# A change to a kernel

A Trainium2 kernel in raw Bass. Each change is traced through the code before it is run; then its result is given, and at the end why.

## The inputs

From the reference program:

~~~python
kernel_name = 'mk_macaron_d1_jaxref_r8_19df3a'
~~~

The reference program's inputs, by name, type and shape:

~~~text
L0_attn_x: float32 [2, 1024, 256]
L0_attn_Wq: float32 [256, 256]
L0_attn_Wk: float32 [256, 256]
L0_attn_Wv: float32 [256, 256]
L0_attn_Wo: float32 [256, 256]
L0_attn_Wg1: float32 [256, 16]
L0_attn_Wg2: float32 [16, 256]
L0_attn_norm_weight: float32 [256]
L0_ffn_gate_weight: float32 [32, 256]
L0_ffn_w1: float32 [32, 128, 256]
L0_ffn_w2: float32 [32, 256, 128]
L0_ffn_w3: float32 [32, 128, 256]
L0_ffn_sw1: float32 [256, 256]
L0_ffn_sw2: float32 [256, 256]
L0_ffn_sw3: float32 [256, 256]
~~~

## The kernel

This version passes the check below. Parts that the changes do not touch are left out, as marked.

~~~python
import numpy as np
import concourse.bass as bass
from concourse import mybir
from contextlib import ExitStack
F32 = mybir.dt.float32
F16 = mybir.dt.float16
I32 = mybir.dt.int32
ALU = mybir.AluOpType
ACT = mybir.ActivationFunctionType
AX = mybir.AxisListType
P = 128
B, N, H = 2, 1024, 256
T = B * N
NT = T // P
KC = H // P
E, I = 32, 128
# ... lines 17 to 21 left out
CH = N // P
# ... lines 23 to 32 left out
def constant_layout():
    parts = [("ident", P), ("before", P), ("iota", P), ("token", NT), ("rank0", NT), ("block", P),
             ("head", HC), ("decay_k", HEADS), ("decay_c", KC), ("decay_q", KC * P), ("cos", CH * HD), ("sin", CH * HD), ("decay", HEADS * P)]
# ... lines 36 to 46 left out
def hold(eng, sem, value, held):
    wait(eng, sem, value)
    eng.sem_inc(held, 1)
class Chain:
# ... lines 51 to 56 left out
    def loop(self, turns, steps, body, start=0):
        before = self.n
        with self.eng.Fori(start, start + turns) as it:
            self.n, self.k = it * steps + (before - start * steps), 0
            body(it)
            assert self.k == steps, (self.k, steps)
        self.n = before + turns * steps
def program(nc, x_in, w13_in, w2_in, gate_in, sw13_in, sw2_in, wqkv_in, wg2_in, wo_in, nw_in,
            const_in, out, table, y_table):
    ctx = ExitStack()
    with ctx:
# ... lines 68 to 97 left out
        s_held = sem("s_held")
# ... lines 99 to 121 left out
        def statistics(dve, ch, i, st, mv, s_var):
            ch(nc.vector.bn_stats(st[:, :], x[:, bass.ds(i * H, H)]))
            dve.sem_inc(s_held, 1)
            nc.vector.bn_aggr(mv, st[:, :]).then_inc(s_var, 1)
        def inverse_root(chp, out, value, width, eps, ready):
            chp(nc.gpsimd.tensor_tensor(out, value, eps, ALU.add))
# ... lines 128 to 143 left out
        def route(f, sem, slots, combine, group):
            with ExitStack() as mem:
# ... lines 146 to 183 left out
                with nc.Block() as block:
# ... lines 185 to 205 left out
                    def _(pool):
# ... lines 207 to 216 left out
                        for it in range(T // TB):
# ... lines 218 to 220 left out
                            for u in range(4):
                                i = it * 4 + u
                                wait(pool, s_yc, i + 1)
                                nc.gpsimd.tensor_tensor(x[:, i * H:(i + 1) * H], x[:, i * H:(i + 1) * H],
                                                        ys[u % 2][:, :], ALU.add).then_inc(s_xa, 1)
# ... lines 226 to 270 left out
                    def _(dve):
# ... lines 272 to 291 left out
                        nc.vector.tensor_copy(before16[:, :], c("before"))
# ... lines 293 to 302 left out
                        ch(nc.vector.tensor_reduce(red[:, :], v3(sc[:, :], E), AX.X, ALU.add))
                        ch(nc.vector.reciprocal(red[:, :], red[:, :]))
                        ch(nc.vector.tensor_tensor(v3(sc[:, :], E), v3(sc[:, :], E), wide(red[:, :], E), ALU.mult))
                        def scales():
                            wait(dve, s_sum, 1)
                            ch(nc.vector.tensor_reduce(total[:, :], bPos[:, 0:NG], AX.X, ALU.add))
                            ch(nc.vector.tensor_scalar(exponent[:, :], total[:, :].bitcast(I32), 24, None,
                                                       ALU.arith_shift_right))
                            nc.vector.tensor_scalar(w_scale[:, :], exponent[:, :], -2.0 ** 23, 204 * 2.0 ** 23,
                                                    ALU.mult, ALU.add).then_inc(s_scale, 1)
                            ch(nc.vector.tensor_scalar(h_scale[:, :], exponent[:, :], 2.0 ** 23, 39 * 2.0 ** 23,
                                                       ALU.mult, ALU.add))
# ... lines 315 to 320 left out
                        def choose(mask, val, n, k):
                            v, m, a, b = v3(val, n), v3(mask, n), t1[:, 0:NT * n], t2[:, 0:NT * n]
# ... lines 323 to 328 left out
                            ch(nc.vector.tensor_reduce(red[:, :], m, AX.X, ALU.add))
                            ch(nc.vector.tensor_tensor_scan(b, ones[:, 0:NT * n], a, 0.0, ALU.mult, ALU.add))
                            ch(nc.vector.tensor_reduce(red2[:, :], v3(a, n), AX.X, ALU.add))
                            ch(nc.vector.tensor_tensor(red2[:, :], v3(b, n)[:, :, n - 1], red2[:, :], ALU.subtract))
                            ch(nc.vector.tensor_tensor(red2[:, :], red2[:, :], red[:, :], ALU.subtract))
                            ch(nc.vector.tensor_scalar(red2[:, :], red2[:, :], float(k), None, ALU.add))
                            ch(nc.vector.tensor_tensor(v3(b, n), v3(b, n), wide(red2[:, :], n), ALU.is_le))
                            ch(nc.vector.tensor_tensor(a, a, b, ALU.mult))
                            ch(nc.vector.tensor_tensor(mask, mask, a, ALU.add))
# ... lines 338 to 341 left out
                        ch(nc.vector.tensor_scalar(start[:, :], bPos[:, G16:G16 + NG], float(P - 1), None, ALU.add))
# ... lines 343 to 345 left out
                        ch(nc.vector.tensor_tensor_scan(end[:, :], ones[:, 0:NG], start[:, :], 0.0, ALU.mult, ALU.add))
                        ch(nc.vector.tensor_tensor(start[:, :], end[:, :], start[:, :], ALU.subtract))
                        ch(nc.vector.tensor_scalar(start[:, :], start[:, :], float(P), None, ALU.mult))
                        ch(nc.vector.tensor_tensor(v3(slot[:, :], NG), v3(bPos[:, 0:G16], NG),
                                                   start[:, :].unsqueeze(1).broadcast_to([P, NT, NG]), ALU.add))
                        ch(nc.vector.tensor_tensor_scan(t1[:, 0:G16], ones[:, 0:G16], gm[:, :], 0.0, ALU.mult, ALU.add))
                        ch(nc.vector.tensor_tensor(v3(t1[:, 0:G16], NG), v3(t1[:, 0:G16], NG),
                                                   wide(c("rank0"), NG), ALU.subtract))
                        for k in range(TOPG):
# ... lines 355 to 357 left out
                            ch(nc.vector.tensor_reduce(v3(slot3[:, :], TOPG)[:, :, k], v3(t2[:, 0:G16], NG),
                                                       AX.X, ALU.add))
# ... lines 360 to 394 left out
                        ch(nc.vector.tensor_reduce(t1[:, 0:ST], cm, AX.X, ALU.add))
# ... lines 396 to 400 left out
                        ch(nc.vector.tensor_reduce(red[:, :], v3(wts[:, :], E), AX.X, ALU.add))
                        ch(nc.vector.tensor_scalar(red[:, :], red[:, :], 1e-20, None, ALU.add))
# ... lines 403 to 499 left out
        def experts(f, sem, slots, group):
            with ExitStack() as mem:
# ... lines 502 to 518 left out
                with nc.Block() as block:
                    @block.gpsimd
                    def _(pool):
                        with pool.Fori(0, ST // (2 * R)) as it:
                            for w in range(2):
# ... lines 524 to 526 left out
                                for u in range(R):
                                    hold(pool, s_free, it * 2 * R + w * R + u + 1, s_held)
# ... lines 529 to 533 left out
                    def _(pe):
# ... lines 535 to 572 left out
                        def step(t, u, q, mid=True, out=True, ahead=True):
                            if ahead:
                                transpose_in(t + 1, (u + 1) % R, q + (u == R - 1))
                            up(t, u)
                            if mid:
                                transpose_mid(t - 1, u - 1)
                            if out:
                                down(t - 2, u - 2)
                        transpose_in(0, 0, 0)
                        wait(pe, s_big, SHIFT * 16)
                        for t in range(R):
                            step(t, t, 0, t > 0, t > 1)
                        with pe.Fori(1, ST // R - 1) as it:
                            for u in range(R):
                                step(it * R + u, u, it)
                        for u in range(R):
                            step(ST - R + u, u, ST // R - 1, ahead=(u < R - 1))
# ... lines 590 to 593 left out
                    def _(act):
# ... lines 595 to 599 left out
                        def step(t, u, yq, out=True, tile=True, ahead=True):
                            if tile and ahead:
                                copy_in(t + 1, u + 1)
                            if tile:
                                wait(act, s_h, t + 1)
                                wait(act, s_g, t + 1)
                                nc.scalar.activation(s1[u % 2][:, :], bH1[u % 2][:, :], ACT.Silu,
                                                     scale=h_scale[:, :].bitcast(F32)).then_inc(s_s, 1)
                            if out:
                                wait(act, s_yp, t - 1)
                                wait(act, s_yst[(u - 2) % R], yq * 16 + 16)
                                nc.scalar.copy(y[(u - 2) % R][:, :], bY[:, 0:H]).then_inc(s_y, 1)
                        copy_in(0, 0)
                        for t in range(R):
                            step(t, t, 0, t > 1)
                        with act.Fori(1, ST // R - 1) as it:
                            for u in range(R):
                                step(it * R + u, u, it - (u < 2))
                        for u in range(R):
                            step(ST - R + u, u, ST // R - 1 - (u < 2), ahead=u < R - 1)
                        step(ST, 0, ST // R - 1, tile=False)
                        step(ST + 1, 1, ST // R - 1, tile=False)
                    @block.vector
                    def _(dve):
# ... lines 624 to 648 left out
                        def step(t, u, ahead=True, mid=True):
                            if ahead:
                                low_in(t + 1, u + 1)
                            product(t, u)
                            if mid:
                                copy_mid(t - 1, u - 1)
                        low_in(0, 0)
                        for t in range(R):
                            step(t, t, mid=t > 0)
                        with dve.Fori(1, ST // R - 1) as it:
                            for u in range(R):
                                step(it * R + u, u)
                        for u in range(R):
                            step(ST - R + u, u, ahead=u < R - 1)
# ... lines 663 to 665 left out
                        for u in range(R):
                            sp.sem_inc(s_yst[u], 16)
                        with sp.Fori(0, ST // R) as it:
                            for u in range(R):
                                wait(sp, s_y, it * R + u + 2)
                                sp.dma_start(y_table[bass.ds((it * R + u) * P, P), :], y[u][:, :]
                                             ).then_inc(s_yst[u], 16)
                        for u in range(R):
                            wait(sp, s_yst[u], ST // R * 16 + 16)
        def gather_back(combine):
            f = 1
            def sem(name):
                return ctx.enter_context(nc.semaphore(name))
            with ExitStack() as mem:
                rows = [mem.enter_context(nc.sbuf_tensor(f"back{u}_{f}", [P, H], F32)) for u in range(2 * TOPG)]
                window = [mem.enter_context(nc.sbuf_tensor(f"bwin{u}_{f}", [P, TOPG], I32)) for u in range(2)]
                s_win, s_add, s_out = sem("b_win"), sem("b_add"), sem("s_out")
                s_rows = [sem(f"b_rows{u}") for u in range(2)]
                with nc.Block() as block:
                    @block.gpsimd
                    def _(pool):
                        with pool.Fori(0, NT // 2) as it:
                            for u in range(2):
                                wait(pool, s_add, it * 2 + u + 1)
                                nc.gpsimd.tensor_copy(window[u][:, :], combine[:, bass.ds((it * 2 + u) * TOPG, TOPG)]
                                                      ).then_inc(s_win, 1)
                                hold(pool, s_win, it * 2 + u + 1, s_held)
                                for k in range(TOPG):
                                    pool.indirect_dma_start(
                                        out=rows[u * TOPG + k][:, :], out_offset=None, in_=y_table,
                                        in_offset=bass.IndirectOffsetOnAxis(ap=window[u][:, k:k + 1], axis=0)
                                    ).then_inc(s_rows[u], 16)
                    @block.vector
                    def _(dve):
                        dve.sem_inc(s_add, 2)
                        def body(it):
                            for u in range(2):
                                xs = x[:, bass.ds((it * 2 + u) * H, H)]
                                wait(dve, s_rows[u], (it + 1) * TOPG * 16)
                                for k in range(TOPG):
                                    ch(nc.vector.tensor_tensor(xs, xs, rows[u * TOPG + k][:, :], ALU.add))
                                dve.sem_inc(s_add, 1)
                        ch.loop(NT // 2, 2 * TOPG, body)
                    @block.sync
                    def _(sp):
                        with sp.Fori(0, NT) as i:
                            wait(sp, s_add, i + 3)
                            sp.dma_start(out[bass.ds(i * P, P), :], x[:, bass.ds(i * H, H)]).then_inc(s_out, 16)
                        wait(sp, s_out, NT * 16)
        def attention(combine):
            with ExitStack() as mem:
                def sb(name, shape, dt=F32):
                    return mem.enter_context(nc.sbuf_tensor(f"{name}_a", shape, dt))
                def pair(name, width, rows=P):
                    return [sb(f"{name}{b}", [rows, width]) for b in range(B)]
                def sem(name):
                    return ctx.enter_context(nc.semaphore(f"a_{name}"))
                st2, mv2, rstd2 = pair("st2_", 6), pair("mv2_", 2), pair("rstd2_", 1)
                st, mv, rstd, window = pair("st", 6), pair("mv", 2), pair("rstd", 1), [
                    mem.enter_context(nc.sbuf_tensor(f"awin{b}", [P, TOPG], I32)) for b in range(B)]
                back = [pair(f"back{k}_", H) for k in range(TOPG)]
                xn, xt, sig, v, g1 = pair("xn", H), pair("xt", H), sb("sig", [P, 2 * H]), pair("v", H), sb("g1", [HEADS, P])
                xg, qk, swap, rot, kd = pair("xg", H), pair("qk", 2 * H), pair("swap", 2 * H), pair("rot", 2 * H), pair("kd", H)
                qT, kT, qd, qx = pair("qT", H), pair("kT", H), pair("qd", H), sb("qx", [P, HEADS * P])
                score, state, outer = pair("score", HEADS * P), pair("state", H), sb("outer", [P, H])
                ms, rs, oT = pair("ms", HEADS), pair("rs", HEADS), pair("oT", H)
                s_var, s_rstd, s_var2, s_rstd2 = (sem(n) for n in ("var", "rstd", "var2", "rstd2"))
                s_win, s_add = sem("win"), sem("add")
                s_back = [sem(f"back{b}") for b in range(B)]
                (xn_ok, tx_ok, xt_ok, proj_ok, pv_ok, sig_ok, v_ok, qx_ok, gate_ok, sg_ok, qk_ok, cos_ok, swap_ok, rot_ok, kd_ok, tt_ok,
                 qt_ok, qd_ok, sp_ok, sm_ok, o_ok, u_ok, ms_ok, rs_ok, xg_ok, ot_ok, oa_ok, wo_ok, xa_ok) = (
                    sem(n) for n in ("xn tx xt proj pv sig v qx gate sg qk cos swap rot kd tt qt qd sp sm o u ms rs xg ot "
                                     "oa wo xa").split())
                bXT, bQK, bV, bGate, bTT, bS, bO = bank[0], bank[1], bank[2], bank[3], bank[4], bank[5:7], bank[7]
                def heads(ap):
                    return ap.rearrange("p (h d) -> p h d", d=HD)
                HEADS_AT = (0, 2, 1, 3)
                def run(stages, loop):
                    def step(n, b):
                        for stage, ahead in stages:
# ... lines 746 to 755 stand in the diff
                    def _(pe):
                        def loop(first, end, body):
                            with pe.Fori(first, end) as n:
                                body(n)
                        for s, k in ((tx_ok, 2), (proj_ok, 2), (pv_ok, 2), (gate_ok, 2), (tt_ok, 2), (o_ok, 2), (ot_ok, 2), (wo_ok, 2)):
                            pe.sem_inc(s, k)
                        def transpose_x(n, b, j):
                            wait(pe, xn_ok, j + 1)
                            wait(pe, xt_ok, j + 1)
                            wait(pe, oa_ok, j + 1)
                            for k in range(KC):
                                last = nc.tensor.transpose(bXT[:, k * P:(k + 1) * P], xn[b][:, k * P:(k + 1) * P], ident)
                            last.then_inc(tx_ok, 1)
                        def project_qk(n, b, j):
                            wait(pe, xt_ok, j + 2)
                            wait(pe, qk_ok, j + 2)
                            for k in range(KC):
                                last = nc.tensor.matmul(bQK[:, :], xt[b][:, k * P:(k + 1) * P],
                                                        wqkv[:, k * QKV:k * QKV + 2 * H],
                                                        start=(k == 0), stop=(k == KC - 1))
                            last.then_inc(proj_ok, 1)
                        def project_v(n, b, j):
                            wait(pe, v_ok, j + 1)
                            for k in range(KC):
                                nc.tensor.matmul(bV[:, 0:H], xt[b][:, k * P:(k + 1) * P],
                                                 wqkv[:, k * QKV + 2 * H:k * QKV + 3 * H],
                                                 start=(k == 0), stop=(k == KC - 1))
                            for k in range(KC):
                                last = nc.tensor.matmul(bV[0:HEADS, H:H + P], wqkv[:, k * QKV + 3 * H:(k + 1) * QKV],
                                                        xt[b][:, k * P:(k + 1) * P], start=(k == 0), stop=(k == KC - 1))
                            last.then_inc(pv_ok, 1)
                        def gate_out(n, b, j):
                            wait(pe, v_ok, j + 2)
                            wait(pe, sg_ok, j + 1)
                            wait(pe, xa_ok, j + 1)
                            nc.tensor.matmul(bGate[:, 0:H], g1[:, :], wg2[:, :], start=True, stop=True
                                             ).then_inc(gate_ok, 1)
                        def transpose_qk(n, b, j):
                            wait(pe, rot_ok, j + 3)
                            wait(pe, qt_ok, j + 1)
                            for k in range(2 * KC):
                                last = nc.tensor.transpose(bTT[:, k * P:(k + 1) * P], rot[b][:, k * P:(k + 1) * P], ident)
                            last.then_inc(tt_ok, 1)
                        def scores(p):
                            def stage(n, b, j):
                                wait(pe, qx_ok, j * 2 + p // 2 + 1)
                                wait(pe, sm_ok, j * 4 + p + 1)
                                r = HEADS_AT[p]
                                k = r * 4 // HC
                                nc.tensor.matmul(bS[p % 2][:, :], kT[b][:, k * P:(k + 1) * P],
                                                 qx[:, r * 4 * P:(r + 1) * 4 * P], start=True, stop=True
                                                 ).then_inc(sp_ok, 1)
                            return stage
                        def before(n, b, j):
                            wait(pe, qd_ok, j + 3)
                            wait(pe, u_ok, j + 2)
                            for k in range(KC):
                                nc.tensor.matmul(bO[:, H + k * P:H + (k + 1) * P], qd[b][:, k * P:(k + 1) * P],
                                                 state[b][:, k * P:(k + 1) * P], start=(k == 0), stop=False,
                                                 skip_group_check=True)
                        def within(p):
                            def stage(n, b, j):
                                wait(pe, sm_ok, j * 4 + 3 + p)
                                for h in range(HEADS_AT[p] * 4, HEADS_AT[p] * 4 + 4):
                                    nc.tensor.matmul(bO[:, H + h * HD:H + (h + 1) * HD],
                                                     score[b][:, h * P:(h + 1) * P],
                                                     v[b][:, h * HD:(h + 1) * HD], start=False,
                                                     stop=(h == HEADS - 1), skip_group_check=True)
                            return stage
                        def update(n, b, j):
                            wait(pe, kd_ok, j + 3)
                            for k in range(KC):
                                last = nc.tensor.matmul(bO[:, k * P:(k + 1) * P], kd[b][:, k * P:(k + 1) * P],
                                                        v[b][:, k * P:(k + 1) * P], start=True, stop=True)
                            last.then_inc(o_ok, 1)
                        def transpose_o(n, b, j):
                            wait(pe, xg_ok, j + 1)
                            wait(pe, oa_ok, j + 3)
                            wait(pe, xt_ok, last_of(j + 4, NT + 1))
                            for k in range(KC):
                                last = nc.tensor.transpose(bXT[:, k * P:(k + 1) * P], xg[b][:, k * P:(k + 1) * P], ident)
                            last.then_inc(ot_ok, 1)
                        def project_o(n, b, j):
                            wait(pe, oa_ok, j + 4)
                            wait(pe, sg_ok, last_of(j + 4, NT + 1))
                            for k in range(KC):
                                last = nc.tensor.matmul(bGate[:, 0:H], oT[b][:, k * P:(k + 1) * P], wo[:, k * H:(k + 1) * H],
                                                        start=(k == 0), stop=(k == KC - 1))
                            last.then_inc(wo_ok, 1)
                        run([(project_qk, 0), (scores(0), -1), (scores(1), -1), (project_v, 0), (scores(2), -1),
                             (gate_out, 0), (transpose_o, -2), (before, -1), (within(0), -1), (scores(3), -1),
                             (within(1), -1), (transpose_x, 1), (project_o, -2), (within(2), -1), (transpose_qk, 0),
                             (within(3), -1), (update, -1)], loop)
                    @block.scalar
                    def _(act):
                        def loop(first, end, body):
                            with act.Fori(first, end) as n:
                                body(n)
                        for s, k in ((xt_ok, 1), (sig_ok, 1), (v_ok, 1), (sg_ok, 1), (qt_ok, 1), (oa_ok, 3)):
                            act.sem_inc(s, k)
                        def copy_xt(n, b, j):
                            wait(act, tx_ok, j + 3)
                            wait(act, pv_ok, j + 1)
                            nc.scalar.copy(xt[b][:, :], bXT[:, 0:H]).then_inc(xt_ok, 1)
                        def sigmoid_qk(n, b, j):
                            wait(act, proj_ok, j + 3)
                            wait(act, qk_ok, j + 2)
                            nc.scalar.activation(sig[:, :], bQK[:, :], ACT.Sigmoid).then_inc(sig_ok, 1)
                        def copy_v(n, b, j):
                            wait(act, pv_ok, j + 3)
                            wait(act, o_ok, j + 1)
                            wait(act, gate_ok, j + 2)
                            nc.scalar.copy(g1[:, :], bV[0:HEADS, H:H + P])
                            nc.scalar.copy(v[b][:, :], bV[:, 0:H]).then_inc(v_ok, 1)
                        def sigmoid_gate(n, b, j):
                            wait(act, gate_ok, j + 3)
                            wait(act, ot_ok, j + 1)
                            nc.scalar.activation(xg[b][:, :], bGate[:, 0:H], ACT.Sigmoid).then_inc(sg_ok, 1)
                        def copy_qk(n, b, j):
                            wait(act, tt_ok, j + 3)
                            wait(act, o_ok, j + 1)
                            wait(act, qd_ok, j + 1)
                            nc.scalar.copy(kT[b][:, :], bTT[:, H:2 * H])
                            wait(act, sp_ok, j * 4)
                            for h in range(HC):
                                last = nc.scalar.activation(
                                    qx[:, :].rearrange("p (k h t) -> p k h t", k=KC, h=HC)[:, :, h, :],
                                    bTT[:, 0:H].rearrange("p (k t) -> p k t", k=KC), ACT.Copy, scale=c("head", h, h + 1))
                                if h % 4 == 3:
                                    last.then_inc(qx_ok, 1)
                            nc.scalar.copy(qT[b][:, :], bTT[:, 0:H]).then_inc(qt_ok, 1)
                        def copy_ot(n, b, j):
                            wait(act, ot_ok, j + 3)
                            wait(act, wo_ok, j + 1)
                            for k in range(KC):
                                last = nc.scalar.activation(oT[b][:, k * P:(k + 1) * P], bXT[:, k * P:(k + 1) * P],
                                                            ACT.Copy, scale=nw[:, k:k + 1])
                            last.then_inc(oa_ok, 1)
                        run([(copy_qk, -1), (sigmoid_qk, 0), (copy_v, 0), (sigmoid_gate, 0), (copy_ot, -2), (copy_xt, 1)], loop)
                    @block.gpsimd
                    def _(pool):
                        for s in (swap_ok, kd_ok, qd_ok):
                            pool.sem_inc(s, 2)
                        def gather_rows(n, b, j):
                            hold(pool, s_add, j + 1, s_held)
                            nc.gpsimd.tensor_copy(window[b][:, :], combine[:, bass.ds((n + b * CH) * TOPG, TOPG)]
                                                  ).then_inc(s_win, 1)
                            hold(pool, s_win, j + 1, s_held)
                            for k in range(TOPG):
                                pool.indirect_dma_start(
                                    out=back[k][b][:, :], out_offset=None, in_=y_table,
                                    in_offset=bass.IndirectOffsetOnAxis(ap=window[b][:, k:k + 1], axis=0)
                                ).then_inc(s_back[b], 16)
                        def rstd_x(n, b, j):
                            wait(pool, s_var, j + 1)
                            inverse_root(chp, rstd[b][:, :], mv[b][:, 1:2], 1, eps_ln[:, :], s_rstd)
                        def swapped(n, b, j):
                            wait(pool, qk_ok, j + 3)
                            hold(pool, rot_ok, j + 1, s_held)
                            for a in range(2):
                                o, i = a * HD // 2, (1 - a) * HD // 2
                                s = const[:, bass.ds(n * HD + (CONST["sin"][0] + o), HD // 2)]
                                last = nc.gpsimd.tensor_tensor(
                                    heads(swap[b][:, :])[:, :, o:o + HD // 2], heads(qk[b][:, :])[:, :, i:i + HD // 2],
                                    s.unsqueeze(1).broadcast_to([P, 2 * HEADS, HD // 2]), ALU.mult)
                            last.then_inc(swap_ok, 1)
                        def decayed_k(n, b, j):
                            wait(pool, rot_ok, j + 3)
                            wait(pool, o_ok, j + 1)
                            nc.gpsimd.tensor_tensor(heads(kd[b][:, :]), heads(rot[b][:, H:2 * H]),
                                                    c("decay_k").unsqueeze(2).broadcast_to([P, HEADS, HD]), ALU.mult
                                                    ).then_inc(kd_ok, 1)
                        def decayed_q(n, b, j):
                            wait(pool, qt_ok, j + 2)
                            wait(pool, o_ok, j + 1)
                            nc.gpsimd.tensor_tensor(qd[b][:, :], qT[b][:, :], c("decay_q"), ALU.mult).then_inc(qd_ok, 1)
                        def rstd_next(n, b, j):
                            wait(pool, s_var2, j + 1)
                            chp(nc.gpsimd.tensor_tensor(rstd2[b][:, :], mv2[b][:, 1:2], eps_ln[:, :], ALU.add))
                            pool.sem_inc(s_held, 1)
                            nc.gpsimd.tensor_tensor(rstds[:, bass.ds(n + b * CH, 1)], rstd2[b][:, :], half[:, 0:1],
                                                    ALU.pow).then_inc(s_rstd2, 1)
                        def rms(n, b, j):
# ... lines 939 to 945 stand in the diff
                        for s, k in ((qk_ok, 2), (rot_ok, 2), (sm_ok, 2), (u_ok, 2), (xa_ok, 3)):
                            dve.sem_inc(s, k)
                        for b in range(B):
                            ch(nc.vector.memset(state[b][:, :], 0.0))
                        dve.sem_inc(s_add, 2)
                        def add_rows(n, b, j):
                            i = n + b * CH
                            xs = x[:, bass.ds(i * H, H)]
                            wait(dve, s_back[b], (n + 1) * TOPG * 16)
                            for k in range(TOPG):
                                ch(nc.vector.tensor_tensor(xs, xs, back[k][b][:, :], ALU.add))
                            dve.sem_inc(s_add, 1)
                            statistics(dve, ch, i, st[b], mv[b][:, :], s_var)
                        def norm(n, b, j):
                            wait(dve, tx_ok, j + 1)
                            wait(dve, s_rstd, j + 1)
                            normalise(xn[b][:, :], n + b * CH, mv[b][:, 0:1], rstd[b][:, :]).then_inc(xn_ok, 1)
                        def silu(n, b, j):
                            wait(dve, sig_ok, j + 2)
                            wait(dve, swap_ok, j + 1)
                            nc.vector.tensor_tensor(qk[b][:, :], sig[:, :], bQK[:, :], ALU.mult).then_inc(qk_ok, 1)
                        def cosine(n, b, j):
                            wait(dve, tt_ok, j + 1)
                            wait(dve, kd_ok, j + 1)
                            wait(dve, qk_ok, j + 3)
                            cos = const[:, bass.ds(n * HD + CONST["cos"][0], HD)]
                            nc.vector.tensor_tensor(heads(rot[b][:, :]), heads(qk[b][:, :]),
                                                    cos.unsqueeze(1).broadcast_to([P, 2 * HEADS, HD]), ALU.mult
                                                    ).then_inc(cos_ok, 1)
                        def rotate(n, b, j):
                            wait(dve, cos_ok, j + 1)
                            wait(dve, swap_ok, j + 3)
                            nc.vector.tensor_tensor(rot[b][:, :], rot[b][:, :], swap[b][:, :], ALU.add).then_inc(rot_ok, 1)
                        def decay_scores(p):
                            def stage(n, b, j):
                                r = HEADS_AT[p]
                                if p == 0:
                                    wait(dve, o_ok, j + 1)
                                wait(dve, sp_ok, j * 4 + p + 1)
                                nc.vector.tensor_tensor(score[b][:, r * 4 * P:(r + 1) * 4 * P], bS[p % 2][:, :],
                                                        c("decay", r * 4 * P, (r + 1) * 4 * P), ALU.mult
                                                        ).then_inc(sm_ok, 1)
                            return stage
                        def gated(n, b, j):
                            wait(dve, o_ok, j + 3)
                            wait(dve, sg_ok, j + 2)
                            nc.vector.tensor_tensor(outer[:, :].rearrange("p (k c) -> p k c", k=KC),
                                                    bO[:, 0:H].rearrange("p (k c) -> p k c", k=KC),
                                                    c("block").unsqueeze(1).broadcast_to([P, KC, P]), ALU.mult)
                            ch(nc.vector.tensor_tensor(xg[b][:, :], xg[b][:, :], bO[:, H:2 * H], ALU.mult))
                            for k in range(KC):
                                s = state[b][:, k * P:(k + 1) * P]
                                nc.vector.scalar_tensor_tensor(s, s, c("decay_c", k, k + 1), outer[:, k * P:(k + 1) * P],
                                                               ALU.mult, ALU.add).then_inc(ch.sem, 1)
                            ch.n, ch.k = ch.n + KC, ch.k + KC
                            wait(dve, ch.sem, ch.n)
                            ch(nc.vector.scalar_tensor_tensor(outer[:, :], xg[b][:, :], 1.0 / HD, xg[b][:, :],
                                                              ALU.mult, ALU.mult))
                            dve.sem_inc(u_ok, 1)
                            nc.vector.tensor_reduce(ms[b][:, :], heads(outer[:, :]), AX.X, ALU.add).then_inc(ms_ok, 1)
                        def scale_heads(n, b, j):
                            wait(dve, rs_ok, j + 1)
                            nc.vector.tensor_tensor(heads(xg[b][:, :]), heads(xg[b][:, :]),
                                                    rs[b][:, :].unsqueeze(2).broadcast_to([P, HEADS, HD]), ALU.mult
                                                    ).then_inc(xg_ok, 1)
                        def add(n, b, j):
# ... lines 1012 to 1025 stand in the diff
def constants():
    p = np.arange(P)
    head = np.arange(KC)[:, None] * (P // HD) + p[None, :] // HD
    slope = (2.0 ** (-8.0 * (np.arange(HEADS) + 1.0) / HEADS))
    half = HD // 2
    theta = (10000.0 ** (-2.0 * np.arange(half) / HD)).astype(np.float32)
    angle = (np.arange(N, dtype=np.float32)[:, None] * theta[None, :]).astype(np.float64)
    cos, sin = (f(angle).reshape(CH, P, half).transpose(1, 0, 2) for f in (np.cos, np.sin))
    gap = p[None, :] - p[:, None]
    decay = np.stack([np.where(gap >= 0, np.exp(-slope[h] * np.maximum(gap, 0)), 0.0)
                      for h in range(HEADS)], 1)
    values = {
        "ident": np.eye(P), "before": (p[:, None] < p[None, :]), "iota": np.tile(p, (P, 1)),
        "token": p[:, None] + P * np.arange(NT)[None, :],
        "rank0": np.tile(TOPG * np.arange(NT) + 1, (P, 1)),
        "block": p[:, None] // HD == p[None, :] // HD,
        "head": p[:, None] // HD == np.arange(HC)[None, :],
        "decay_k": np.exp(-slope[None, :] * (P - 1.0 - p[:, None])),
        "decay_c": np.exp(-slope[head] * P).T,
        "decay_q": np.exp(-slope[head][:, :, None] * (p + 1.0)).transpose(1, 0, 2).reshape(P, -1),
        "cos": np.concatenate([cos, cos], 2).reshape(P, -1),
        "sin": np.concatenate([-sin, sin], 2).reshape(P, -1),
        "decay": decay.reshape(P, -1),
    }
    out = np.concatenate([np.asarray(values[name], np.float32) for name in CONST], 1)
    assert out.shape == (P, CONST_W)
    return np.ascontiguousarray(out)
def kernel(**inputs):
    import concourse.bacc as bacc
    from concourse.bass_utils import run_bass_kernel_spmd
    a = {k.split("_", 2)[2]: np.asarray(v) for k, v in inputs.items()}
    def rows(m, chunks):
        return m.reshape(chunks, P, -1).transpose(1, 0, 2).reshape(P, -1)
    w13 = np.stack([a["w1"], a["w3"]]).reshape(2, NG, EG, I, KC, P).transpose(5, 1, 4, 0, 2, 3)
    arrays = {
        "x": a["x"].reshape(T, H),
        "w13": w13.reshape(P, -1),
        "w2": a["w2"].transpose(2, 0, 1).reshape(I, -1),
        "gate": rows(a["gate_weight"].T, KC),
        "sw13": rows(np.concatenate([a["sw1"].T, a["sw3"].T], 1), KC),
        "sw2": rows(a["sw2"].T, KS),
        "wqkv": rows(np.concatenate([a["Wq"], a["Wk"], a["Wv"], a["Wg1"]], 1), KC),
        "wg2": a["Wg2"],
        "wo": rows(a["Wo"], KC),
        "nw": rows(a["norm_weight"][:, None], KC),
        "const": constants(),
    }
    arrays = {k: np.ascontiguousarray(v) for k, v in arrays.items()}
    nc = bacc.Bacc("TRN2", target_bir_lowering=False, num_devices=1)
    args = [nc.dram_tensor("in_" + k, v.shape, F32, kind="ExternalInput").ap() for k, v in arrays.items()]
    args.append(nc.dram_tensor("out_x", (T, H), F32, kind="ExternalOutput").ap())
    args.append(nc.dram_tensor("token_table", (T, ROW), F32, kind="Internal").ap())
    args.append(nc.dram_tensor("slot_table", (ST * P, H), F32, kind="Internal").ap())
    program(nc, *args)
    result = run_bass_kernel_spmd(nc, [{"in_" + k: v for k, v in arrays.items()}], core_ids=[0])
    return result.results[0]["out_x"].reshape(B, N, H)
~~~

## The check

Each version is built for the chip and then run in the instruction-level simulator with its race detector on. The run must end, and the outputs must be finite and agree with the reference within bounds. A version can fail by a data race, a semaphore race, a deadlock, NaN or inf, wrong values, a read of memory that it has not written, or a refusal by the build. The simulator fills memory that was never written with NaN and refuses most reads of bytes that still belong to an earlier tile.

## Change 1, to the kernel above

~~~diff
--- before.py
+++ after.py
@@ -746,10 +746,10 @@
                             m, c = n + (b + ahead) // B, (b + ahead) % B
                             if not isinstance(m, int) or 0 <= m < CH:
                                 stage(m, c, m * B + c)
-                    for j in range(-3, B):
+                    for j in range(-3, 2 * B):
                         step(j // B, j % B)
-                    loop(1, CH - 2, lambda n: [step(n, b) for b in range(B)])
-                    for j in range((CH - 2) * B, NT + 2):
+                    loop(2, CH - 2, lambda n: [step(n, b) for b in range(B)])
+                    for j in range((CH - 2) * B, NT + 3):
                         step(j // B, j % B)
                 with nc.Block() as block:
                     @block.tensor
@@ -939,7 +939,7 @@
                             wait(pool, ms_ok, j + 1)
                             inverse_root(chp, rs[b][:, :], ms[b][:, :], HEADS, eps_rms[:, :], rs_ok)
                         run([(decayed_q, -1), (swapped, 0), (gather_rows, 3), (decayed_k, 0), (rstd_x, 2), (rms, -1),
-                             (rstd_next, -2)],
+                             (rstd_next, -3)],
                             lambda first, end, body: chp.loop(end - first, 3 * B, body, first))
                     @block.vector
                     def _(dve):
@@ -1012,14 +1012,15 @@
                             wait(dve, wo_ok, j + 3)
                             xs = x[:, bass.ds((n + b * CH) * H, H)]
                             nc.vector.tensor_tensor(xs, xs, bGate[:, 0:H], ALU.add).then_inc(xa_ok, 1)
+                        def stats_next(n, b, j):
+                            i = n + b * CH
                             hold(dve, xa_ok, j + 4, s_held)
-                            i = n + b * CH
                             statistics(dve, ch, i, st2[b], mv2[b][:, :], s_var2)
                             wait(dve, s_var2, j + 1)
                             ch(nc.vector.tensor_copy(mean_var[:, bass.ds(2 * i, 2)], mv2[b][:, :]))
                         mask = [decay_scores(p) for p in range(4)]
                         run([(norm, 1), (mask[0], -1), (mask[1], -1), (silu, 0), (scale_heads, -2), (cosine, 0),
-                             (mask[2], -1), (rotate, 0), (mask[3], -1), (add_rows, 2), (add, -2), (gated, -1)],
+                             (mask[2], -1), (rotate, 0), (mask[3], -1), (stats_next, -3), (add_rows, 2), (gated, -1), (add, -2)],
                             lambda first, end, body: ch.loop(end - first, B * (KC + 2 + TOPG + 3), body, first))
         ffn(0, attention)
         ffn(1, gather_back)
~~~

### Trace

1. The hunks, in order:
- `run`: the prologue becomes `range(-3, 2 * B)`, the loop starts at 2, and the epilogue runs to `NT + 3`. This covers every engine.
- Pool: `rstd_next` moves from -2 to -3. It reads `mv2[b]` and writes `rstd2`, `rstds` and `s_rstd2`.
- DVE: the tail of `add` becomes `stats_next`, which touches `xa_ok`, `s_held`, `st2`, `mv2`, `s_var2` and `mean_var`.
- DVE list: `(stats_next, -3)` goes before `add_rows`, and `add` goes after `gated`.

2. Loop bounds. NT = 16, CH = 8, B = 2. Prologue steps are -3..3, the loop has n = 2..5 (steps 4..11), and the epilogue is steps 12..18. Ahead -3 gives item 1 at step 4, item 8 at step 11 and item 15 at step 18. Ahead +3 gives item 0 at step -3 and item 14 at step 11. Inside the loop no range test applies to a symbolic m, and m stays within 0..7. Starting at n = 1 would have given item -1, so the new start is needed. Closed by `0 <= m < CH` and these numbers.

3. Chain counts. Per item on DVE, `add_rows` has TOPG + 1, `gated` has 1 + KC + 1, and `stats_next` has 1 + 1. The sum is KC + 2 + TOPG + 3, as passed. The Pool stages per turn are the same set, so `3 * B` still holds. `chp.loop` and `ch.loop` take `first`, now 2, as the start, so the offset `before - start * steps` follows.

4. Does moving `add` behind `gated` deadlock? At step j, `gated` of item j-1 waits `o_ok` ≥ j+2, from PE's `update` at the end of step j. PE passes `project_o(j-2)` before that. It also needs `rot_ok` and `sm_ok`, which DVE issues before `gated`. `gate_out(j)` waits `xa_ok` ≥ j+1. With 3 initial credits that is `add(j-3)`, issued in DVE step j-1, whose `wo_ok` comes from PE step j-1. For j = 8 it needs 9 = 3 + 6 adds (items 0..5). No cycle.

5. Bank bGate. `project_o(j-2)` waits `sg_ok`, so `sigmoid_gate(j)` has read the bank. `gate_out(j+1)` waits `xa_ok` ≥ j+2, which covers `add(j-2)`. The later add therefore still reads before the overwrite, and the accesses do not meet.

6. `stats_next(j)` holds `xa_ok` ≥ j+4, which is 3 + (j+1) adds. At step 18 for item 15 that is 19, and `add(15)` ran at step 17. The x columns are complete before `bn_stats`. `st2[b]` reuse is ordered by DVE's own wait on `s_var2`. `s_var2` has one incrementing engine, in order.

7. Does anything order `bn_aggr` into `mv2[b]` after Pool's read for the item two before? `stats_next` has no wait on `s_rstd2`, so the order must come indirectly. `rstd_next(j)` now sits at Pool step j+3, last, and `stats_next(j+2)` at DVE step j+5. Middle case j = 4: the Pool read is in step 7 and the write in DVE step 11. DVE's `rotate` for item 8 waits `swap_ok` from Pool step 8, after `chp` of step 7. Ordered.

8. The last items. `swapped` ends at item 15, step 15. Item 14: `stats_next(14)` is at DVE step 17, and the earlier read is `rstd_next(12)` at Pool step 15. `scale_heads(15)` at DVE step 17 waits `rs_ok` ≥ 16, from `rms(15)` at Pool step 16. Ordered.
Item 15: `stats_next(15)` writes `mv2[1]` at DVE step 18. The previous reader is `rstd_next(13)`, at Pool step 16. The Pool list there ends with `(rms, -1), (rstd_next, -3)`, so `rms(15)` precedes that read and its `rs_ok` says nothing about it.

9. Other routes for item 15. After `rms(15)` the printed Pool code raises only `s_held`, its chain and `s_rstd2`, and no printed DVE, PE or ACT stage waits on these. `add(15)` waits `wo_ok`, which leads through `oa_ok`, `ot_ok`, `xg_ok` and `scale_heads(15)` to the same `rms(15)`. `xa_ok` and `s_var2` are DVE's own. The Trainium overview ("What this means for kernel authors") calls engines independent, with unsynchronised access to the same memory a hazard. The tensor `bn_aggr(mv2[1])` write and `tensor_tensor(rstd2[1], mv2[1][:, 1:2], ...)` read are unordered.

10. Was this so before? `rstd_next(13)` then sat at Pool step 15, ahead of `rms(15)` at step 16. `scale_heads(15)` at DVE step 17 ordered it before the write in that step's `add(15)`. The shift to -3 loses that edge.

11. Forecast: the loops, counts and bGate hold. The write of `mv2[1]` for item 15 against the Pool read for item 13 has no ordering path in the printed lines. In time the read would likely finish first, so values would be right, but a race detector working from ordering should report it.

Verdict before the run: it fails with a data race (chance of passing: 12 in 100).

### Result

The version failed with a data race.

~~~text
RaceCondition: Single-core race (core 0)
WRITE(mv2_1_a) without proper synchronization with prior op READ(mv2_1_a) which is Pool instruction #349, but this WRITE is only synchronized with Pool instructions through #348.
Prior Instruction I-5313 :  PL TensorTensor wait:S[a_var2]>=14 out=[dt.float32@rstd2_1_a_set:[[1, 128], [1, 1]]] in=[dt.float32@mv2_1_a_set+1:[[2, 128], [1, 1]], dt.float32@eps_ln_set:[[1, 128], [1, 1]]] op=AluOpType.add  update:S[s_chp]++1
Current Instruction I-6094 : DVE BNStatsAggregate out=[dt.float32@mv2_1_a_set:[[2, 128], [1, 2]]] in=[dt.float32@st2_1_a_set:[[6, 128], [1, 6]]]  update:S[a_var2]++1
~~~

## Trying a fix

Steps 8 and 9 found this fault: Pool #349, the `tensor_tensor` into `rstd2_1_a` waiting `a_var2` >= 14, is `rstd_next(13)`, and the DVE write of `mv2_1_a` is `bn_aggr` in `stats_next(15)`. A repair must order `stats_next(j)` after `rstd_next(j - 2)`; two credits on `s_rstd2` allow that.

~~~diff
--- before.py
+++ after.py
@@ -895,5 +895,5 @@
                     @block.gpsimd
                     def _(pool):
-                        for s in (swap_ok, kd_ok, qd_ok):
+                        for s in (swap_ok, kd_ok, qd_ok, s_rstd2):
                             pool.sem_inc(s, 2)
                         def gather_rows(n, b, j):
@@ -1015,4 +1015,5 @@
                         def stats_next(n, b, j):
                             i = n + b * CH
+                            wait(dve, s_rstd2, j + 1)
                             hold(dve, xa_ok, j + 4, s_held)
                             statistics(dve, ch, i, st2[b], mv2[b][:, :], s_var2)
~~~

Two credits plus items 0 to j - 2 make j + 1, so item 15 waits for 16, reached by `rstd_next(13)`. Its final instruction follows the read through `chp`. Pool reaches that increment in step j + 1, needing DVE work only up to that step, while DVE waits in step j + 3, so no cycle appears. Chain counts stay unchanged. The remaining risk is a second fault that the first hid after the late bGate read. Chance of passing: 90 in 100.

The patched version passed the check.

The run confirms that the write and the read are now ordered in the simulator; the patched version was not run on a chip. The patch cures the fault and keeps every moved stage. It gives up a little freedom: `bn_stats` waits too, though `bn_aggr` alone writes `mv2[b]`. The wait could also stand after `hold(dve, xa_ok, j + 4, s_held)`. That the raise follows the read "through `chp`" is likely, since its body is left out.

## Why change 1 failed

The deciding rule comes from the message, and the code shows the missing wait: a write must be synchronised with the prior read by another engine. Before the change no wait of its own protected `mv2[b]`. The read stood one Pool step earlier, so a semaphore raised for another buffer, `rs_ok`, happened to cover it.

On a chip the hazard is real by the overview page, since engines are independent. DVE however reaches the write only through a chain across several engines, so whether item 13 would ever read wrong statistics is unclear (not run).

The trace in hindsight. The forecast was right. Steps 8 and 9 decided it. Step 7 is false in "the write in DVE step 11": the step's own rule j+5 gives step 9 for item 6. The order still holds, since `rotate` for item 8 at DVE step 8 waits `swap_ok` from Pool step 8. Step 3 leans on `TOPG` as a symbol, and step 7 on `chp`, whose body is left out. The patched version keeps the moved stages and the new loop bounds, which settles the doubts of steps 2 to 6 for the simulator. Step 11's remark that the read would likely finish first was not run on a chip.

To carry over. When a software-pipelined stage is shifted a step later, recheck every reuse of the buffers it reads, the last items in the drain too: a release that came indirectly from a neighbouring stage's semaphore may now be raised before the read.
